# A change to a kernel

A Trainium2 kernel in raw Bass. Each change is traced through the code before it is run; then its result is given, and at the end why.

## The inputs

The reference program's inputs, by name, type and shape:

~~~text
x: float32 [4, 256, 256]
ctx_2048: float32 [4, 256, 256]
itok_BxS_13_99985: int32 [4, 256]
L0_attn_Wq: float32 [256, 256]
L0_attn_Wk: float32 [256, 256]
L0_attn_Wv: float32 [256, 256]
L0_attn_Wo: float32 [256, 256]
L0_xattn_gamma: float32 []
L0_ffn_w_up: float32 [512, 256]
L0_ffn_w_down: float32 [256, 512]
L1_attn_Wq: float32 [256, 32, 64]
L1_attn_bq: float32 [32, 64]
L1_attn_Wk: float32 [256, 8, 64]
L1_attn_bk: float32 [8, 64]
L1_attn_Wv: float32 [256, 8, 64]
L1_attn_bv: float32 [8, 64]
L1_attn_Wo: float32 [32, 64, 256]
L1_attn_bo: float32 [256]
L1_attn_sinks: float32 [32]
L1_ffn_gate_w: float32 [32, 256]
L1_ffn_Wg: float32 [32, 256, 96]
L1_ffn_Wu: float32 [32, 256, 96]
L1_ffn_Wd: float32 [32, 96, 256]
L1_ffn_cWg: float32 [16, 256, 128]
L1_ffn_cWu: float32 [16, 256, 128]
L1_ffn_cWd: float32 [16, 128, 256]
~~~

## The kernel

This version passes the check below. Parts that the changes do not touch are left out, as marked.

~~~python
import numpy as np
import concourse.bass as bass
from concourse import mybir
from contextlib import ExitStack
F32 = mybir.dt.float32
F32R = mybir.dt.float32r
BF16 = mybir.dt.bfloat16
U32 = mybir.dt.uint32
ALU = mybir.AluOpType
ACT = mybir.ActivationFunctionType
AX = mybir.AxisListType
B, S, D = 4, 256, 256
P = 128
NT = B * S // P
KD = D // P
# ... lines 16 to 18 left out
H1, HKV, D1 = 32, 8, 64
NQ1, NKV1 = H1 * D1, HKV * D1
NE, INTER = 32, 96
# ... lines 22 to 24 left out
EPS = 1e-5
# ... lines 26 to 29 left out
def need(eng, sem, value):
    if not (isinstance(value, int) and value <= 0):
        eng.wait_ge(sem, value)
# ... lines 33 to 36 left out
        self.eng, self.sem, self.n = eng, sem, 0
# ... lines 38 to 41 left out
class Store:
    def __init__(self, nc, stack, passing=True):
        self.nc, self.stack, self.passing = nc, stack, passing
    def sb(self, name, shape, dt=F32):
        return self.stack.enter_context(self.nc.sbuf_tensor(name, shape, dt))
    def ps(self, name, shape, dt=F32):
        return self.stack.enter_context(self.nc.psum_tensor(name, shape, dt))
    spent = []
    def sem(self, name):
        sem = self.nc.alloc_semaphore(name)
        if self.passing:
            Store.spent.append(sem)
        return sem
# ... lines 55 to 58 left out
def spread(pool, KM, keys, heads):
    shape = [P, KM.shape[1], S]
    return pool.tensor_tensor(KM, keys.unsqueeze(1).to_broadcast(shape),
                              heads.unsqueeze(2).to_broadcast(shape), ALU.mult)
def attention(nc, consts, name, units, stage_q, stage_k, stage_v, out_of, *, width, pairs, mask=None, causal=False,
              scale=1.0, sinks_of=None):
    NB = units // 2
    with ExitStack() as stack:
        st = Store(nc, stack)
# ... lines 68 to 70 left out
        KM = st.sb(name + "_KM", [P, 2, nk, S])
# ... lines 72 to 74 left out
        PT = st.sb(name + "_PT", [P, 2, 4, 2, P])
# ... lines 76 to 82 left out
        psT = st.ps(name + "_psT", [P, 4, 2, P])
        psO = st.ps(name + "_psO", [P, 2, 512])
# ... lines 85 to 95 left out
        turned = st.sem(name + "_turned")
# ... lines 97 to 101 left out
        stored = st.sem(name + "_stored")
        ident = consts["ident"]
        block = stack.enter_context(nc.Block())
        def keys(u):
# ... lines 106 to 188 left out
        def _(act):
            def body(k, u, I):
# ... lines 191 to 203 left out
                if current(I):
# ... lines 205 to 207 left out
                    for h in range(4):
                        src = Sm[:, u % 2, h, 0:n] if mask is not None else psS[:, u % 2, h, 0:n]
# ... lines 210 to 217 left out
        def _(dve):
            for w in range(2):
                stage_q(Qs[:, w], w, w, 0).then_inc(staged_q, 1)
            def body(k, u, I):
# ... lines 222 to 241 left out
                if current(I):
# ... lines 243 to 246 left out
                    else:
                        sinks, negs = sinks_of(2 * I + u // 2, u // 2, I)
# ... lines 249 to 265 left out
                if lags(k, u, I, 4):
                    v = u
                    dve.wait_ge(mixed, k - 3)
                    src = psO[:, v % 2, 0:2 * P].rearrange("p (j q) -> p j q", j=2) if pairs else psO[:, v % 2, 0:P]
# ... lines 270 to 276 left out
        self.groups, self.rows, self.q, self.k, self.v, self.out, self.merged = groups, rows, q, k, v, out, merged
def head_attention(nc, c, name, heads, *, mask=None, scale=1.0, sinks=None, new_sinks=()):
# ... lines 279 to 281 left out
    with ExitStack() as stack:
        st = Store(nc, stack)
# ... lines 284 to 286 left out
        PT = st.sb(name + "_PT", [P, 2, 2048])
# ... lines 288 to 292 left out
        psT = st.ps(name + "_psT", [P, 2, 2, S])
        psO = st.ps(name + "_psO", [P, 2, 512])
# ... lines 295 to 301 left out
        turned = st.sem(name + "_turned")
# ... lines 303 to 305 left out
        stored = st.sem(name + "_stored")
        block = stack.enter_context(nc.Block())
        def turned_to(g, n):
            if heads.merged:
                kept = PT[:, g % 2, :].rearrange("p (h k j q) -> p h k j q", h=2, k=2, j=2)
# ... lines 311 to 313 left out
        def _(pe):
# ... lines 315 to 326 left out
            def turn(t):
                pe.wait_ge(normed, t + 1)
                for u in range(2):
                    if u == 0:
                        need(pe, copied_a, t)
                    else:
                        need(pe, copied_v, t)
                    for qt in range(2):
                        for kt in range(2):
                            last = nc.tensor.transpose(psT[:, u, kt, qt * P:(qt + 1) * P],
                                                       Pr[:, t % 4, 2 * u + qt, kt * P:(kt + 1) * P], c["ident"])
                    last.then_inc(turned, 1)
            def mix(g, kt):
# ... lines 340 to 343 left out
                if heads.merged:
                    kept = PT[:, g % 2, :].rearrange("p (h k n) -> p h k n", h=2, k=2)
# ... lines 346 to 363 left out
        def _(dve):
            def peak(t):
# ... lines 366 to 374 left out
                else:
# ... lines 376 to 380 left out
                    nc.vector.tensor_scalar(nm[:, t % 2, :], mx[:, t % 2, :], -scale, None,
                                            ALU.mult).then_inc(maxed, 4)
            def invert(t):
                dve.wait_ge(expd, 4 * t + 4)
                need(dve, normed, t - 1)
                nc.vector.reciprocal(rd[:, t % 2, :], den[:, t % 2, :]).then_inc(recip, 1)
            def keep(t):
                dve.wait_ge(turned, 2 * t + 2)
                need(dve, mixed, t // 2 - 1)
# ... lines 390 to 396 stand in the diff
                if t < slots:
                    peak(t)
                if 0 <= t - LT < slots:
                    keep(t - LT)
                if t - LT - 4 >= 0 and (t - LT) % 2 == 0:
                    store((t - LT - 4) // 2)
        @block.scalar
        def _(act):
            def exps(t):
                need(act, turned, 2 * (t - 3))
                need(act, recip, t - 1)
                if sinks is not None:
                    act.wait_ge(sunk, sum(1 for s in new_sinks if s <= t))
                for n in range(4):
                    act.wait_ge(maxed, 4 * t + n + 1)
                    src = Sm[:, t % 2, n, 0:width] if mask is not None else psS[:, 2 * (t % 2) + n // 2, n % 2, :]
# ... lines 413 to 415 left out
            def keep(t):
                act.wait_ge(turned, 2 * t + 1)
                need(act, mixed, t // 2 - 1)
                nc.scalar.activation(turned_to(t // 2, 2 * (t % 2)), psT[:, 0, :, :],
                                     ACT.Copy).then_inc(copied_a, 1)
# ... lines 421 to 426 left out
        def _(pool):
            def sink(t):
                need(pool, expd, 4 * (t - 1))
                first = sinks(t // 2, 2 * (t % 2), 2)
                pool.tensor_copy(Sm[:, t % 2, :, S].rearrange("p (u t) -> p u t", u=2),
                                 first.unsqueeze(2).to_broadcast([P, 2, 2])).then_inc(sunk, 1)
            def norm(t):
                pool.wait_ge(recip, t + 1)
                p = Pr[:, t % 4, :, 0:S]
                pool.tensor_tensor(p, p, rd[:, t % 2, :].unsqueeze(2).to_broadcast([P, 4, S]),
                                   ALU.mult).then_inc(normed, 1)
# ... lines 438 to 452 left out
        self.eps = consts["eps"]
# ... lines 454 to 459 left out
    def stat(self, t, last=None):
# ... lines 461 to 492 left out
def project_0(nc, c, XT, W0, QT, KT, V, WU, WD, ternary, loads):
    with ExitStack() as stack:
        st = Store(nc, stack)
        ps = st.ps("p0_ps", [P, 8, 512])
        T1 = st.sb("p0_T1", [P, 2, 512])
        T2 = st.sb("p0_T2", [P, 2, 512])
        made = st.sem("p0_made")
        rot = st.sem("p0_rot")
        roped = st.sem("p0_roped")
        v_made = st.sem("p0_v_made")
        v_kept = st.sem("p0_v_kept")
# ... lines 504 to 509 left out
        block = stack.enter_context(nc.Block())
        jobs = [(a, half, n) for a in range(2) for half in range(KD) for n in range(2)]
# ... lines 512 to 535 left out
        def _(dve):
            flat = [WU.rearrange("p k n -> p (k n)"), WD.rearrange("p k n -> p (k n)")]
# ... lines 538 to 565 left out
        def _(pool):
            for i, (a, half, n) in enumerate(jobs):
                pool.wait_ge(rot, 2 * (i + 1))
                out = (QT, KT)[a].rearrange("p (b h) s -> p b h s", h=KD)[:, 2 * n:2 * n + 2, half, :]
                pool.tensor_tensor(out, T1[:, i % 2, :].rearrange("p (b s) -> p b s", b=2),
                                   T2[:, i % 2, :].rearrange("p (b s) -> p b s", b=2),
                                   ALU.add).then_inc(roped, 1)
        @block.scalar
        def _(act):
            for t in range(NT):
                act.wait_ge(v_made, t + 1)
                out = V.rearrange("p (b g) k c -> p b g k c", g=4)[:, t // 2, :, t % 2, :]
                nc.scalar.activation(out, ps[:, 4 + t % 4, 0:D].rearrange("p (g c) -> p g c", g=4),
                                     ACT.Copy).then_inc(v_kept, 1)
def output_norm(nc, c, name, X, product, tiles_in=None):
    with ExitStack() as stack:
        st = Store(nc, stack)
        ps = st.ps(name + "_ps", [P, 4, 512])
        ln = Norm(nc, c, st, name)
        made = st.sem(name + "_made")
        taken = st.sem(name + "_taken")
        block = stack.enter_context(nc.Block())
        @block.tensor
        def _(pe):
            for t in range(NT):
                need(pe, taken, t - 3)
                product(pe, ps[:, t % 4, 0:D], t).then_inc(made, 1)
        @block.vector
        def _(dve):
            ln.begin(dve)
            for t in range(NT):
                dve.wait_ge(made, t + 1)
                nc.vector.tensor_tensor(ln.R[:, t, :], ps[:, t % 4, 0:D], X[:, t, :],
                                        ALU.add).then_inc(taken, 1)
                dve.wait_ge(taken, t + 1)
                ln.stat(t)
            ln.apply(dve, X)
        @block.scalar
        def _(act):
            ln.root(act)
def cross_norm(nc, c, X, Y, gamma):
    with ExitStack() as stack:
        st = Store(nc, stack)
        ln = Norm(nc, c, st, "lx")
        block = stack.enter_context(nc.Block())
        @block.vector
        def _(dve):
            ln.begin(dve)
            for t in range(NT):
                last = nc.vector.scalar_tensor_tensor(
                    out=ln.R[:, t, :], in0=Y[:, t, :], scalar=gamma[:, 0:1], in1=X[:, t, :],
                    op0=ALU.mult, op1=ALU.add)
            ln.chain.link(last)
            ln.stats_of(range(NT))
            ln.apply(dve, X)
        @block.scalar
        def _(act):
            ln.root(act)
def feed_forward_0(nc, c, X, HAD, ternary, loads):
    with ExitStack() as stack:
        st = Store(nc, stack)
        TU, TD, wsc = ternary.TU, ternary.TD, ternary.scale
        xt = st.sb("ff_xt", [P, KD, P])
# ... lines 629 to 636 left out
        full = st.sb("ff_full", [P, 2, 4, P])
# ... lines 638 to 645 left out
        psX = st.ps("ff_psX", [P, 512])
# ... lines 647 to 657 left out
        ident, identb = c["ident"], c["identb"]
# ... lines 659 to 665 left out
        block = stack.enter_context(nc.Block())
# ... lines 667 to 726 left out
        def _(act):
# ... lines 728 to 748 left out
            def keep_h(t):
                act.wait_ge(s["hT"], t + 1)
                need(act, s["rot2"], t)
                nc.scalar.activation(hT[:, :, :], psH[:, :, :], ACT.Copy).then_inc(s["hTc"], 1)
            def keep_rot2(t):
                act.wait_ge(s["rot2"], t + 1)
                need(act, s["mixed"], t - 1)
                nc.scalar.activation(z[:, t % 2], psR2.rearrange("p (b n) -> p b n", b=4),
                                     ACT.Copy).then_inc(s["rot2c"], 1)
            def round2(t):
                act.wait_ge(s["q2"], t + 1)
                need(act, s["q2T"], t)
                nc.scalar.activation(q2b[:, :], q2[:, :], ACT.Copy, bias=-MAGIC).then_inc(s["q2b"], 1)
            def keep_q2(t):
                act.wait_ge(s["q2T"], t + 1)
                need(act, s["down"], t)
                nc.scalar.activation(q2T[:, :, :], psQ2[:, 0:I0].rearrange("p (k t) -> p k t", k=4),
                                     ACT.Copy).then_inc(s["q2Tc"], 1)
# ... lines 767 to 770 left out
        def _(pool):
            link = Chain(pool, s["pool"]).link
            def mix(t):
                pool.wait_ge(s["rot2c"], t + 1)
                need(pool, s["mixed"], t)
                r = t % 2
                pool.tensor_tensor(half[:, 0::2, :], z[:, r, 0::2, :], z[:, r, 1::2, :], ALU.add)
                link(pool.tensor_tensor(half[:, 1::2, :], z[:, r, 0::2, :], z[:, r, 1::2, :], ALU.subtract))
                need(pool, s["q2"], t - 1)
                pool.tensor_tensor(full[:, r, 0:2, :], half[:, 0:2, :], half[:, 2:4, :], ALU.add)
                pool.tensor_tensor(full[:, r, 2:4, :], half[:, 0:2, :], half[:, 2:4, :],
                                   ALU.subtract).then_inc(s["mixed"], 1)
            for t in range(NT):
                mix(t)
        @block.vector
        def _(dve):
            ln.begin(dve)
            link = ln.chain.link
            def quantise(jobs):
# ... lines 790 to 805 left out
                each(lambda i, t, src, out, norm, done: nc.vector.tensor_scalar(
                    out, out, -127.0, MAGIC, ALU.max, ALU.add).then_inc(s[done], 1))
            def quantise_both(time):
                jobs = []
                if 0 <= time - 6 < NT:
                    dve.wait_ge(s["mixed"], time - 5)
                    need(dve, s["q2b"], time - 6)
                    jobs.append((1, time - 6, full[:, (time - 6) % 2].rearrange("p b n -> p (b n)"), q2[:, :], rd1, "q2"))
                if 0 <= time - 1 < NT:
                    dve.wait_ge(s["rot"], time)
                    need(dve, s["q1b"], time - 1)
                    jobs.append((0, time - 1, psR[:, 0:D], q1[:, :], rd0, "q1"))
                if jobs:
                    quantise(jobs)
            def take(t):
                dve.wait_ge(s["down"], t + 1)
                nc.vector.scalar_tensor_tensor(out=ln.R[:, t, :], in0=psY[:, 0:D],
                                               scalar=dq[:, 1, t:t + 1], in1=X[:, t, :],
                                               op0=ALU.mult, op1=ALU.add).then_inc(s["taken"], 1)
                dve.wait_ge(s["taken"], t + 1)
                ln.stat(t)
            for time in range(NT + 8):
                quantise_both(time)
# ... lines 829 to 974 stand in the diff
        E = B
        tf = st.sb("te_tf", [P, NT])
        ge = st.sb("te_ge", [P, E + 1, NT])
        own = st.sb("te_own", [P, E, NT])
        xt = st.sb("te_xt", [P, KD, P])
        h = st.sb("te_h", [P, D])
# ... lines 981 to 983 left out
        psX = st.ps("te_psX", [P, 512])
        psH = st.ps("te_psH", [P, E, D])
        psA = st.ps("te_psA", [P, 512])
        psY = st.ps("te_psY", [P, E, D])
        psL = st.ps("te_psL", [P, 512])
        turned = (psX, psA)
# ... lines 990 to 992 left out
        s = {n: st.sem("te_" + n) for n in ("xT", "xt", "h", "picked", "sg", "a", "aT", "at", "down", "taken",
                                           "zT", "zt", "logits")}
        in_rows = st.sem("te_in_rows")
        block = stack.enter_context(nc.Block())
        @block.sync
        def _(sp):
            sp.wait_ge(ln.normed, NT)
            sp.dma_start(rows.rearrange("(t p) d -> p t d", p=P), X[:]).then_inc(in_rows, 16)
            sp.wait_ge(in_rows, 16)
        @block.tensor
        def _(pe):
            pe.wait_ge(loads["ctxT"], 16)
            def x_turn(t):
# ... lines 1006 to 1009 left out
                last.then_inc(s["xT"], 1)
# ... lines 1011 to 1017 left out
            def up(t):
                pe.wait_ge(s["xt"], t + 1)
                need(pe, s["picked"], t)
                by_experts(psH, xt).then_inc(s["h"], 1)
# ... lines 1022 to 1028 left out
            def down(t):
                pe.wait_ge(s["at"], t + 1)
# ... lines 1031 to 1040 left out
            def logit(t):
                pe.wait_ge(s["zt"], t + 1)
                if t == 0:
                    pe.wait_ge(loads["gate"], 16)
# ... lines 1045 to 1113 left out
def route(nc, c, tiles):
    with ExitStack() as stack:
        st = Store(nc, stack)
# ... lines 1117 to 1125 left out
        before = st.sb("ro_before", [P, P], BF16)
        ones = st.sb("ro_ones", [P, P], BF16)
        full = st.sb("ro_full", [P, NE])
# ... lines 1129 to 1146 left out
        block = stack.enter_context(nc.Block())
# ... lines 1148 to 1174 left out
        def _(act):
            nc.scalar.activation(before[:, :], c["before"], ACT.Copy)
            nc.scalar.activation(ones[:, :], c["ones"], ACT.Copy).then_inc(s["bf16"], 1)
            act.wait_ge(s["shift"], 1)
            for t in range(NT):
                nc.scalar.activation(ex[:, t, :], lg[:, t, :], ACT.Exp, bias=nmx[:, t:t + 1])
        @block.gpsimd
        def _(pool):
            for k in range(TOPK):
                which = slice(k * NT, (k + 1) * NT)
                pool.wait_ge(s["located"], k + 1)
                pool.tensor_tensor(in_tile[:, which, :], in_tile[:, which, :].bitcast(F32),
                                   c["pairs"][:, which].unsqueeze(2).to_broadcast([P, NT, NTILE]),
                                   ALU.mult).then_inc(s["numbered"], 1)
# ... lines 1189 to 1261 left out
LAG = 6
# ... lines 1263 to 1273 left out
def experts(nc, c, tiles, W, rows, pairs, loads):
    NB = NTILE // 4
    with ExitStack() as stack:
        st = Store(nc, stack)
        xg = st.sb("ex_xg", [P, 4, D])
        xt = st.sb("ex_xt", [P, 2, KD, P])
# ... lines 1280 to 1285 left out
        psX = st.ps("ex_psX", [P, 2, 512])
# ... lines 1287 to 1297 left out
        block = stack.enter_context(nc.Block())
# ... lines 1299 to 1312 left out
        def _(pool):
# ... lines 1314 to 1323 left out
            def body(k, u, I):
# ... lines 1325 to 1337 left out
                late = lagging(k, u, I, LAG)
# ... lines 1339 to 1354 left out
        def _(pe):
            held = []
            def body(k, u, I):
# ... lines 1358 to 1373 left out
                if one:
                    j, v, J = one
                    e, ch = expert_of(1)
# ... lines 1377 to 1400 left out
                if three:
                    j, v, J = three
                    e, ch = expert_of(3)
# ... lines 1404 to 1440 left out
        def _(dve):
            dve.wait_ge(s["padded"], 1)
            def body(k, u, I):
                one = lagging(k, u, I, 1)
                if one:
# ... lines 1446 to 1450 left out
                    nc.vector.scalar_tensor_tensor(out=a[:, v % 2, 1, :],
                                                   in0=psG[:, v % 2, 2 * INTER + CINTER:2 * (INTER + CINTER)],
                                                   scalar=SMALL_SCALE, in1=sg[:, v % 2, INTER:],
                                                   op0=ALU.mult, op1=ALU.mult).then_inc(s["acted"], 1)
# ... lines 1455 to 1470 left out
def combine(nc, c, X, tiles, pairs, out):
    with ExitStack() as stack:
        st = Store(nc, stack)
# ... lines 1474 to 1484 left out
        block = stack.enter_context(nc.Block())
        @block.sync
        def _(sp):
            for t in range(0, NT):
                sp.dma_start(G[:, t], view[t]).then_inc(came[t], 16)
            for n in range(2):
                sp.wait_ge(ln.normed, 4 * n + 4)
                sp.dma_start(out[4 * n:4 * n + 4].rearrange("t p d -> p t d"),
                             Z[:, 4 * n:4 * n + 4, :]).then_inc(written, 16)
            sp.wait_ge(written, 32)
        @block.scalar
        def _(act):
            for t in by_pool:
                act.wait_ge(came[t], 16)
                for k in range(TOPK):
                    last = nc.scalar.activation(G[:, t, k, :], G[:, t, k, :], ACT.Copy,
                                                scale=tiles.weight[:, k, t:t + 1])
                last.then_inc(scaled, 1)
            ln.root(act)
        @block.gpsimd
        def _(pool):
            link = Chain(pool, order).link
            for n, t in enumerate(by_pool):
                pool.wait_ge(scaled, n + 1)
                for k in range(TOPK):
                    last = pool.tensor_tensor(ln.R[:, t, :], X[:, t, :] if k == 0 else ln.R[:, t, :],
                                              G[:, t, k, :], ALU.add)
                    if k < TOPK - 1:
                        link(last)
                last.then_inc(summed, 1)
        @block.vector
        def _(dve):
            ln.begin(dve)
            for group in by_vector:
                for t in group:
                    dve.wait_ge(came[t], 16)
                for k in range(TOPK):
                    for t in group:
                        last = nc.vector.scalar_tensor_tensor(
                            out=ln.R[:, t, :], in0=G[:, t, k, :], scalar=tiles.weight[:, k, t:t + 1],
                            in1=X[:, t, :] if k == 0 else ln.R[:, t, :], op0=ALU.mult, op1=ALU.add)
                    ln.chain.link(last)
                for t in group:
                    ln.stat(t, last=False)
            for n, t in enumerate(by_pool):
                dve.wait_ge(summed, n + 1)
# ... lines 1531 to 1538 stand in the diff
        Store.spent.clear()
        top = Store(nc, stack, passing=False)
        X = top.sb("X", [P, NT, D])
        TB = top.sb("table", [P, sum(TABLE.values())])
        identb = top.sb("identb", [P, P], BF16)
        CT = top.sb("CT", [P, B, KD, D])
        TOK = top.sb("TOK", [P, NT], mybir.dt.int32)
        GM = top.sb("GM", [P, 1])
        loads = {n: top.sem("load_" + n) for n in (
            "x", "xT0", "xT1", "w0q", "w0k", "w0v", "consts", "ctx", "ctxT", "tok", "gamma", "wo0", "wff", "had", "w1",
            "bias1", "wo1", "sinks", "bo1", "gate", "w_in", "c_in", "w_out", "c_out")}
        rows = nc.dram_tensor("rows", (NT * P, D), F32, kind="Internal").ap()
        pairs = nc.dram_tensor("pairs", (TOPK * NT * P, D), F32, kind="Internal").ap()
        c, at = {}, 0
        for n, width in TABLE.items():
            c[n] = TB[:, at:at + width]
# ... lines 1555 to 1562 stand in the diff
        ea = Store(nc, early)
        W1 = ea.sb("W1", [P, KD, NQ1 + 2 * NKV1])
        BO1 = ea.sb("BO1", [P, D])
        SK = ea.sb("SK", [P, H1])
        WO1 = W1.rearrange("p k n -> p (k n)")[:, 0:2 * HKV * D].rearrange("p (v o) -> p v o", o=D)
        with ExitStack() as layer0:
            l0 = Store(nc, layer0)
            CTX = l0.sb("CTX", [P, NT, D])
            WO0 = l0.sb("WO0", [P, 4, D])
            WU = l0.sb("WU", [P, KD, I0])
            WD = l0.sb("WD", [P, I0 // P, D])
            HAD = l0.sb("HAD", [P, KD, D])
            ternary = Ternary(l0)
            with ExitStack() as attn0:
                a0 = Store(nc, attn0)
                XT = a0.sb("XT", [P, KD, B * S])
                W0 = a0.sb("W0", [P, 5, KD, D])
                QT = a0.sb("QT", [P, B * KD, S])
                KT = a0.sb("KT", [P, B * KD, S])
                V = a0.sb("V", [P, 16, 2, 64])
                AT = a0.sb("AT", [P, 16, S])
                with nc.Block() as block:
                    @block.sync
                    def _(sp):
                        xTs = xT.rearrange("(k p) s -> p k s", p=P)
                        for n in range(2):
                            sp.dma_start(XT[:, :, n * 512:(n + 1) * 512],
                                         xTs[:, :, n * 512:(n + 1) * 512]).then_inc(loads["xT%d" % n], 16)
                        sp.dma_start(TB[:], table).then_inc(loads["consts"], 16)
                        sp.dma_start(X[:], x.rearrange("t p d -> p t d")).then_inc(loads["x"], 16)
                        sp.dma_start(WO0[:], wo0.rearrange("g p o -> p g o")).then_inc(loads["wo0"], 16)
                        sp.dma_start(WU[:], wu.rearrange("(k p) o -> p k o", p=P)).then_inc(loads["wff"], 16)
                        sp.dma_start(WD[:], wd.rearrange("(k p) o -> p k o", p=P)).then_inc(loads["wff"], 16)
                        sp.dma_start(HAD[:], had.rearrange("(k p) o -> p k o", p=P)).then_inc(loads["had"], 16)
                    @block.scalar
                    def _(act):
                        for n, m in (("q", slice(0, 2)), ("k", slice(2, 4)), ("v", slice(4, 5))):
                            act.dma_start(W0[:, m], w0[m].rearrange("m (k p) o -> p m k o", p=P)
                                          ).then_inc(loads["w0" + n], 16)
                        act.dma_start(CTX[:], ctx.rearrange("t p d -> p t d")).then_inc(loads["ctx"], 16)
                        act.dma_start(CT[:], ctxT.rearrange("b (k p) s -> p (b k) s", p=P)).then_inc(loads["ctxT"], 16)
                        act.dma_start(TOK[:], tok).then_inc(loads["tok"], 16)
                        act.dma_start(GM[:], gamma.to_broadcast([P, 1])).then_inc(loads["gamma"], 16)
                        act.dma_start(W1[:], w1.rearrange("(k p) o -> p k o", p=P)).then_inc(loads["w1"], 16)
                        act.dma_start(SK[:], sinks.to_broadcast([P, H1])).then_inc(loads["sinks"], 16)
                        act.dma_start(BO1[:], bo1.to_broadcast([P, D])).then_inc(loads["bo1"], 16)
# ... lines 1609 to 1620 left out
                def product0(pe, out, t):
                    if t == 0:
                        pe.wait_ge(loads["wo0"], 16)
# ... lines 1624 to 1629 left out
                    def _(dve):
                        dve.wait_ge(loads["x"], 16)
                        nc.vector.tensor_copy(identb[:], c["ident"])
                output_norm(nc, c, "o0", X, product0)
            with ExitStack() as attnx:
                ax = Store(nc, attnx)
                Y = ax.sb("Y", [P, NT, D])
                with nc.Block() as block:
                    @block.tensor
                    def _(pe):
                        pe.wait_ge(loads["ctx"], 16)
                        pe.wait_ge(loads["ctxT"], 16)
                head_attention(nc, c, "ax", Heads(
                    8, DX, lambda g, n, qt: X[n * DX:(n + 1) * DX, g, qt * P:(qt + 1) * P],
                    lambda g, n: CTX[n * DX:(n + 1) * DX, g, :],
                    lambda g, n, kt: CT[:, g // 2, kt, (g % 2) * P + n * DX:(g % 2) * P + (n + 1) * DX],
                    lambda g: Y[:, g, :], merged=False), scale=INV_SQRT32)
                with nc.Block() as block:
                    @block.vector
                    def _(dve):
                        dve.wait_ge(loads["gamma"], 16)
                cross_norm(nc, c, X, Y, GM)
            feed_forward_0(nc, c, X, HAD, ternary, loads)
        recycle(nc)
# ... lines 1654 to 1669 stand in the diff
                    sp.dma_start(WO1, wo1.rearrange("(v p) o -> p v o", p=P)).then_inc(loads["wo1"], 16)
                @block.vector
                def _(dve):
                    dve.wait_ge(loads["sinks"], 16)
                    nc.vector.tensor_scalar(NSK[:], SK[:], -1.0, None, ALU.mult)
            def sinks_of(g, n, count):
# ... lines 1676 to 1684 stand in the diff
                @block.vector
                def _(dve):
                    dve.wait_ge(loads["bo1"], 16)
                    for t in range(NT):
                        nc.vector.tensor_tensor(X[:, t, :], X[:, t, :], BO1[:], ALU.add)
            def product1(pe, out, t):
                if t == 0:
# ... lines 1692 to 1698 stand in the diff
        early.close()
        tiles = Tiles(top)
        with ExitStack() as moe:
            m = Store(nc, moe)
            W = Weights(m)
            GW = m.sb("GW", [P, KD, NE])
            with nc.Block() as block:
                @block.sync
                def _(sp):
                    sp.dma_start(GW[:], gate.rearrange("(k p) e -> p k e", p=P)).then_inc(loads["gate"], 16)
                    sp.dma_start(W.w_in[:], w_in).then_inc(loads["w_in"], 16)
                    sp.dma_start(W.c_in[:], c_in).then_inc(loads["c_in"], 16)
                    sp.dma_start(W.w_out[0:INTER], w_out).then_inc(loads["w_out"], 16)
                    sp.dma_start(W.c_out[:], c_out).then_inc(loads["c_out"], 16)
# ... lines 1713 to 1716 left out
def constants():
    f = np.float32
    part = np.arange(P)
    inv0 = f(1.0) / f(10000.0) ** (np.arange(0, DK0, 2, dtype=f) / f(DK0))
    ang0 = np.outer(np.arange(S, dtype=f), inv0).astype(f)
    row = (part % DK0) // 2
    sign = np.where(part % 2 == 0, -1.0, 1.0).astype(f)[:, None]
# ... lines 1724 to 1731 stand in the diff
        ident=np.eye(P), ones=np.ones((P, P)), hm=part[:, None] // DK0 == np.arange(8),
        hx=part[:, None] // DX == np.arange(4), pm=part[:, None] // D1 == np.arange(2),
        slots=np.tile(np.arange(P), (P, 1)), before=part[:, None] < part,
# ... lines 1735 to 1741 stand in the diff
        had = np.block([[had, had], [had, -had]])
    return np.ascontiguousarray(table), np.ascontiguousarray(had.astype(f))
def arrays_of(inputs):
    g = {n: np.asarray(a) for n, a in inputs.items()}
    x, ctx = g["x"], g["ctx_2048"]
    swap = np.arange(D) ^ 1
    wq, wk, wv = g["L0_attn_Wq"], g["L0_attn_Wk"], g["L0_attn_Wv"]
# ... lines 1749 to 1754 stand in the diff
        x=x.reshape(NT, P, D), xT=x.reshape(B * S, D).T, ctx=ctx.reshape(NT, P, D),
# ... lines 1756 to 1764 stand in the diff
        w_out=g["L1_ffn_Wd"].transpose(1, 0, 2),
        c_in=tiled(np.concatenate([g["L1_ffn_cWg"], g["L1_ffn_cWu"]], axis=2)),
        c_out=g["L1_ffn_cWd"].transpose(1, 0, 2), table=table)
def kernel(**inputs):
    import concourse.bacc as bacc
    from concourse.bass_utils import run_bass_kernel_spmd
    nc = bacc.Bacc("TRN2", target_bir_lowering=False, num_devices=1)
    arrays, args = {}, []
    for name, a in arrays_of(inputs).items():
        a = np.ascontiguousarray(a)
        arrays["in_" + name] = a
        args.append(nc.dram_tensor("in_" + name, a.shape, mybir.dt.from_np(a.dtype), kind="ExternalInput").ap())
    out = nc.dram_tensor("out_0", (NT, P, D), F32, kind="ExternalOutput").ap()
    decoder(nc, *args, out)
    r = run_bass_kernel_spmd(nc, [arrays], core_ids=[0])
    return r.results[0]["out_0"].reshape(B, S, D)
~~~

## The check

Each version is built for the chip and then run in the instruction-level simulator with its race detector on. The run must end, and the outputs must be finite and agree with the reference within bounds. A version can fail by a data race, a semaphore race, a deadlock, NaN or inf, wrong values, a read of memory that it has not written, or a refusal by the build. The simulator fills memory that was never written with NaN and refuses most reads of bytes that still belong to an earlier tile.

## Change 1, to the kernel above

~~~diff
--- before.py
+++ after.py
@@ -390,7 +390,8 @@
                 nc.vector.tensor_copy(turned_to(t // 2, 2 * (t % 2) + 1), psT[:, 1, :, :]).then_inc(copied_v, 1)
             def store(g):
                 dve.wait_ge(mixed, g + 1)
-                nc.vector.tensor_copy(heads.out(g), psO[:, g % 2, 0:512 if heads.merged else S]).then_inc(stored, 1)
+                src = psO[:, g % 2, :].rearrange("p (j s) -> p j s", j=2) if heads.merged else psO[:, g % 2, 0:S]
+                nc.vector.tensor_copy(heads.out(g), src).then_inc(stored, 1)
             for t in range(slots + LT + 3):
                 if 0 <= t - 1 < slots:
                     invert(t - 1)
@@ -829,146 +830,127 @@
                 if time >= 8:
                     take(time - 8)
             ln.apply(dve, X)
-def project_1(nc, c, X, W1, BIAS, QT, KT, V, loads):
-    CH = (NQ1 + 2 * NKV1) // 512
+def project_1(nc, c, X, W1, BQK, BV, QT, KT, V, loads):
+    PAIRS1 = HKV // 4 + HKV
     with ExitStack() as stack:
         st = Store(nc, stack)
-        xt = st.sb("p1_xt", [P, 2, KD, P])
-        qs = st.sb("p1_qs", [P, 2, 512])
-        T1 = st.sb("p1_T1", [P, 2, 512])
-        T2 = st.sb("p1_T2", [P, 2, 512])
-        qr = st.sb("p1_qr", [P, 2, 1024])
-        ps = st.ps("p1_ps", [P, 2, 512])
-        psX = st.ps("p1_psX", [P, 512])
-        psT = st.ps("p1_psT", [P, 2, 2, 512])
+        XT = st.sb("p1_XT", [P, KD, NT * P])
+        T = st.sb("p1_T", [P, 2, 4, 512])
+        E = st.sb("p1_E", [P, 3, 2, 512])
+        ps = st.ps("p1_ps", [P, 3, 2, 512])
+        psX = st.ps("p1_psX", [P, KD, 2 * P])
+        psV = st.ps("p1_psV", [P, 512])
         xT = st.sem("p1_xT")
         xk = st.sem("p1_xk")
         made = st.sem("p1_made")
-        biased = st.sem("p1_biased")
-        cosd = st.sem("p1_cosd")
-        sind = st.sem("p1_sind")
+        turned = st.sem("p1_turned")
         roped = st.sem("p1_roped")
-        turned = st.sem("p1_turned")
-        kept = st.sem("p1_kept")
+        moved_e = st.sem("p1_moved_e")
+        moved_o = st.sem("p1_moved_o")
+        v_made = st.sem("p1_v_made")
+        v_kept = st.sem("p1_v_kept")
         block = stack.enter_context(nc.Block())
-        chunks = [(t, ch) for t in range(NT) for ch in range(CH)]
-        rotary = [(t, ch) for t, ch in chunks if ch < CH - 1]
-        seq = {tc: i for i, tc in enumerate(rotary)}
-        w_of = lambda kv, t: kv * B + t // 2
+        jobs = [(n, g) for n in range(2) for g in range(PAIRS1)]
+        keys = HKV // 4
+        v_after = {2: 0, 5: 1, 8: 2, 12: 3}
+        def copies(g):
+            return 8 if g < keys else 4
+        landed = [0]
+        for n, g in jobs:
+            landed.append(landed[-1] + 16 * copies(g))
+        def homes(n, g, e):
+            for h in range(4):
+                if g < keys:
+                    for r in range(2):
+                        yield h, KT[r * D1 + e * 32:r * D1 + (e + 1) * 32, 4 * g + h, 2 * n:2 * n + 2, :]
+                else:
+                    at = (h % 2) * D1 + e * 32
+                    yield h, QT[at:at + 32, g - keys, h // 2, 2 * n:2 * n + 2, :]
+        def move(queue, e, sem):
+            for i, (n, g) in enumerate(jobs):
+                queue.wait_ge(roped, 2 * i + 1 + e)
+                for h, home in homes(n, g, e):
+                    queue.dma_start(home, E[32 * h:32 * h + 32, i % 3, e, :].rearrange("p (b s) -> p b s", b=2)
+                                    ).then_inc(sem, 16)
+        @block.sync
+        def _(sp):
+            move(sp, 0, moved_e)
+            sp.wait_ge(moved_e, landed[-1])
+            sp.wait_ge(moved_o, landed[-1])
         @block.tensor
         def _(pe):
+            def turn_x(r):
+                need(pe, xk, r)
+                for k in range(KD):
+                    for t in range(2):
+                        last = nc.tensor.transpose(psX[:, k, t * P:(t + 1) * P],
+                                                   X[:, 2 * r + t, k * P:(k + 1) * P], c["ident"][:, :])
+                last.then_inc(xT, 1)
+            def values(t):
+                pe.wait_ge(xk, t // 2 + 1)
+                need(pe, v_kept, t)
+                for k in range(KD):
+                    last = nc.tensor.matmul(psV[:, :], XT[:, k, t * P:(t + 1) * P],
+                                            W1[:, k, PAIRS1 * 2 * P:PAIRS1 * 2 * P + NKV1],
+                                            start=(k == 0), stop=(k == KD - 1))
+                last.then_inc(v_made, 1)
+            turn_x(0)
+            turn_x(1)
             pe.wait_ge(loads["w1"], 16)
-            def turn_x(t):
-                need(pe, xk, t)
-                for k in range(KD):
-                    last = nc.tensor.transpose(psX[:, k * P:(k + 1) * P],
-                                               X[:, t, k * P:(k + 1) * P], c["ident"][:, :])
-                last.then_inc(xT, 1)
-            def turn(r):
-                t, ch = rotary[r]
-                pe.wait_ge(roped, r + 1)
-                need(pe, kept, r - 1)
-                for j in range(4 if ch < 4 else 8):
-                    last = nc.tensor.transpose(psT[:, r % 2, j // 4, (j % 4) * P:(j % 4 + 1) * P],
-                                               qr[:, r % 2, j * P:(j + 1) * P], c["ident"][:, :])
-                last.then_inc(turned, 1)
-            turn_x(0)
-            late = []
-            for i, (t, ch) in enumerate(chunks):
-                if ch == 0:
-                    pe.wait_ge(xk, t + 1)
-                need(pe, biased, i - 1)
-                for k in range(KD):
-                    last = nc.tensor.matmul(ps[:, i % 2, :], xt[:, t % 2, k, :],
-                                            W1[:, k, ch * 512:(ch + 1) * 512],
-                                            start=(k == 0), stop=(k == KD - 1))
-                last.then_inc(made, 1)
-                if ch == 2 and t + 1 < NT:
-                    turn_x(t + 1)
-                if (t, ch) in seq:
-                    late.append(seq[(t, ch)])
-                if len(late) > 2:
-                    turn(late.pop(0))
-            for r in late:
-                turn(r)
+            for i, (n, g) in enumerate(jobs):
+                if i in (1, 3):
+                    turn_x(2 + i // 2)
+                pe.wait_ge(xk, 2 * n + 2)
+                need(pe, turned, i - 2)
+                for e in range(2):
+                    for k in range(KD):
+                        last = nc.tensor.matmul(ps[:, i % 3, e, :], W1[:, k, (2 * g + e) * P:(2 * g + e + 1) * P],
+                                                XT[:, k, n * 512:(n + 1) * 512],
+                                                start=(k == 0), stop=(k == KD - 1))
+                    last.then_inc(made, 1)
+                if i in v_after:
+                    values(v_after[i])
+            for t in range(len(v_after), NT):
+                values(t)
         @block.scalar
         def _(act):
-            def keep_x(t):
-                act.wait_ge(xT, t + 1)
-                need(act, made, (t - 1) * CH)
-                nc.scalar.activation(xt[:, t % 2, :, :], psX[:, 0:D].rearrange("p (k t) -> p k t", k=KD),
-                                     ACT.Copy).then_inc(xk, 1)
-            keep_x(0)
-            for r, (t, ch) in enumerate(rotary):
-                if ch == 2 and t + 1 < NT:
-                    keep_x(t + 1)
-                act.wait_ge(turned, r + 1)
-                at = slice((t % 2) * P, (t % 2 + 1) * P)
-                if ch < 4:
-                    for kv in range(2):
-                        last = nc.scalar.activation(
-                            QT[:, w_of(2 * ch + kv, t), :, at],
-                            psT[:, r % 2, 0, kv * D:(kv + 1) * D].rearrange("p (j t) -> p j t", j=2),
-                            ACT.Copy)
-                else:
-                    dst = KT.rearrange("p (v b) s -> p v b s", b=B)[:, :, t // 2, at]
-                    last = nc.scalar.activation(dst, psT[:, r % 2, :, :].rearrange(
-                        "p a (j t) -> p (a j) t", j=4), ACT.Copy)
-                last.then_inc(kept, 1)
+            for r in range(4):
+                act.wait_ge(xT, r + 1)
+                nc.scalar.activation(XT[:, :, 2 * r * P:(2 * r + 2) * P], psX[:, :, :], ACT.Copy).then_inc(xk, 1)
+            move(act, 1, moved_o)
         @block.vector
         def _(dve):
-            def sum_up(r):
-                t, ch = rotary[r]
-                dve.wait_ge(sind, r + 1)
-                dve.wait_ge(cosd, r + 1)
-                need(dve, turned, r - 1)
-                if ch < 4:
-                    nc.vector.tensor_tensor(qr[:, r % 2, 0:512], T1[:, r % 2, :], T2[:, r % 2, :],
-                                            ALU.add).then_inc(roped, 1)
-                else:
-                    dup = qr[:, r % 2, :].rearrange("p (v a d) -> p v a d", v=HKV, a=2)
-                    for a in range(2):
-                        last = nc.vector.tensor_tensor(
-                            dup[:, :, a, :], T1[:, r % 2, :].rearrange("p (v d) -> p v d", v=HKV),
-                            T2[:, r % 2, :].rearrange("p (v d) -> p v d", v=HKV), ALU.add)
-                    last.then_inc(roped, 1)
-            dve.wait_ge(loads["bias1"], 16)
-            for i, (t, ch) in enumerate(chunks):
-                dve.wait_ge(made, i + 1)
-                if ch == CH - 1:
-                    out = V.rearrange("p (v b) k d -> p v b k d", b=B)[:, :, t // 2, t % 2, :]
-                    nc.vector.tensor_tensor(out, ps[:, i % 2, :].rearrange("p (v d) -> p v d", v=HKV),
-                                            BIAS[:, ch * 512:(ch + 1) * 512].rearrange("p (v d) -> p v d", v=HKV),
-                                            ALU.add).then_inc(biased, 1)
-                    continue
-                r = seq[(t, ch)]
-                need(dve, cosd, r - 1)
-                nc.vector.tensor_tensor(qs[:, r % 2, :], ps[:, i % 2, :], BIAS[:, ch * 512:(ch + 1) * 512],
-                                        ALU.add).then_inc(biased, 1)
-                if r > 0:
-                    sum_up(r - 1)
-                dve.wait_ge(biased, i + 1)
-                q = qs[:, r % 2, :].rearrange("p (h j e) -> p h j e", h=8, e=2)
-                o = T2[:, r % 2, :].rearrange("p (h j e) -> p h j e", h=8, e=2)
-                tab = c["sin1"][:, t % 2, :].rearrange("p (j e) -> p j e", e=2)
-                for e in range(2):
-                    last = nc.vector.tensor_tensor(
-                        o[:, :, :, e], q[:, :, :, 1 - e],
-                        tab[:, :, e].unsqueeze(1).to_broadcast([P, 8, 32]), ALU.mult)
-                last.then_inc(sind, 1)
-            sum_up(len(rotary) - 1)
+            def value(t):
+                dve.wait_ge(v_made, t + 1)
+                out = V.rearrange("p (v b) k d -> p v b k d", b=B)[:, :, t // 2, t % 2, :]
+                nc.vector.tensor_tensor(out, psV.rearrange("p (v d) -> p v d", v=HKV),
+                                        BV.rearrange("p (v d) -> p v d", v=HKV), ALU.add).then_inc(v_kept, 1)
+            dve.wait_ge(loads["bias1"], 32)
+            for i, (n, g) in enumerate(jobs):
+                need(dve, roped, 2 * (i - 1))
+                for part, (e, table) in enumerate(((0, "cos1"), (0, "sin1"), (1, "sin1"), (1, "cos1"))):
+                    if part % 2 == 0:
+                        dve.wait_ge(made, 2 * i + e + 1)
+                    last = nc.vector.scalar_tensor_tensor(
+                        out=T[:, i % 2, part, :].rearrange("p (b s) -> p b s", b=2),
+                        in0=ps[:, i % 3, e, :].rearrange("p (b s) -> p b s", b=2),
+                        scalar=BQK[:, 2 * g + e:2 * g + e + 1],
+                        in1=c[table].unsqueeze(1).to_broadcast([P, 2, S]), op0=ALU.add, op1=ALU.mult)
+                last.then_inc(turned, 1)
+                if i in v_after:
+                    value(v_after[i])
+            for t in range(len(v_after), NT):
+                value(t)
         @block.gpsimd
         def _(pool):
-            for i, (t, ch) in enumerate(chunks):
-                if (t, ch) not in seq:
-                    continue
-                r = seq[(t, ch)]
-                pool.wait_ge(biased, i + 1)
-                need(pool, roped, r - 1)
-                pool.tensor_tensor(T1[:, r % 2, :].rearrange("p (h d) -> p h d", h=8),
-                                   qs[:, r % 2, :].rearrange("p (h d) -> p h d", h=8),
-                                   c["cos1"][:, t % 2, :].unsqueeze(1).to_broadcast([P, 8, D1]),
-                                   ALU.mult).then_inc(cosd, 1)
+            for i in range(len(jobs)):
+                pool.wait_ge(turned, i + 1)
+                need(pool, moved_e, landed[max(0, i - 2)])
+                pool.tensor_tensor(E[:, i % 3, 0, :], T[:, i % 2, 0, :], T[:, i % 2, 2, :],
+                                   ALU.subtract).then_inc(roped, 1)
+                need(pool, moved_o, landed[max(0, i - 2)])
+                pool.tensor_tensor(E[:, i % 3, 1, :], T[:, i % 2, 3, :], T[:, i % 2, 1, :],
+                                   ALU.add).then_inc(roped, 1)
 def token_experts(nc, c, X, CT, TOK, GW, tiles, loads, rows):
     with ExitStack() as stack:
         st = Store(nc, stack)
@@ -1531,8 +1513,8 @@
                 ln.stat(t, last=(n == len(by_pool) - 1))
             ln.apply(dve, Z)
 TABLE = dict(ident=P, ones=P, hm=8, hx=4, pm=2, slots=P, before=P, pairs=TOPK * NT, past=1, cos0=S,
-             sin0=S, causal=2 * S, window=2 * S, cos1=2 * D1, sin1=2 * D1, eps=1)
-def decoder(nc, x, xT, ctx, ctxT, tok, w0, wo0, gamma, wu, wd, had, w1, bias1, wo1, bo1, sinks, gate,
+             sin0=S, causal=2 * S, window=2 * S, cos1=S, sin1=S, eps=1)
+def decoder(nc, x, xT, ctx, ctxT, tok, w0, wo0, gamma, wu, wd, had, w1, bqk, bv, wo1, bo1, sinks, gate,
             w_in, w_out, c_in, c_out, table, out):
     stack = ExitStack()
     with stack:
@@ -1555,8 +1537,6 @@
             at += width
         for n in ("causal", "window"):
             c[n] = c[n].rearrange("p (h s) -> p h s", h=2)
-        for n in ("cos1", "sin1"):
-            c[n] = c[n].rearrange("p (h d) -> p h d", h=2)
         c["identb"] = identb
         c["rsqrt512"] = RSQRT512
         early = ExitStack()
@@ -1654,16 +1634,18 @@
         with ExitStack() as layer1:
             l1 = Store(nc, layer1)
             NSK = l1.sb("NSK", [P, H1])
-            QT1 = l1.sb("QT1", [P, 32, 2, S])
-            KT1 = l1.sb("KT1", [P, 32, S])
+            QT1 = l1.sb("QT1", [P, HKV, 2, B, S])
+            KT1 = l1.sb("KT1", [P, HKV, B, S])
             V1 = l1.sb("V1", [P, 32, 2, D1])
             with ExitStack() as proj1:
-                BIAS = Store(nc, proj1).sb("BIAS", [P, NQ1 + 2 * NKV1])
+                BQK = Store(nc, proj1).sb("BQK", [P, 20])
+                BV = Store(nc, proj1).sb("BV", [P, NKV1])
                 with nc.Block() as block:
                     @block.sync
                     def _(sp):
-                        sp.dma_start(BIAS[:], bias1.to_broadcast([P, NQ1 + 2 * NKV1])).then_inc(loads["bias1"], 16)
-                project_1(nc, c, X, W1, BIAS, QT1, KT1, V1, loads)
+                        sp.dma_start(BQK[:], bqk).then_inc(loads["bias1"], 16)
+                        sp.dma_start(BV[:], bv.to_broadcast([P, NKV1])).then_inc(loads["bias1"], 16)
+                project_1(nc, c, X, W1, BQK, BV, QT1, KT1, V1, loads)
             with nc.Block() as block:
                 @block.sync
                 def _(sp):
@@ -1676,9 +1658,10 @@
                 first = (g // B) * 4 + n
                 return NSK[:, first:first + count]
             head_attention(nc, c, "a1", Heads(
-                32, D1, lambda g, n, qt: QT1[(n % 2) * D1:(n % 2 + 1) * D1, g, n // 2, qt * P:(qt + 1) * P],
-                lambda g, n: KT1[(n % 2) * D1:(n % 2 + 1) * D1, g, :], lambda g, h, kt: V1[:, g, kt, :],
-                lambda g: QT1[:, g, :, :].rearrange("p j s -> p (j s)"), merged=True),
+                32, D1, lambda g, n, qt: QT1[(n % 2) * D1:(n % 2 + 1) * D1, g // B, n // 2, g % B,
+                                                         qt * P:(qt + 1) * P],
+                lambda g, n: KT1[(n % 2) * D1:(n % 2 + 1) * D1, g // B, g % B, :], lambda g, h, kt: V1[:, g, kt, :],
+                lambda g: QT1[:, g // B, :, g % B, :], merged=True),
                 mask=c["window"], sinks=sinks_of,
                 new_sinks=[2 * B * kv + j for kv in range(HKV) for j in range(2)])
             with nc.Block() as block:
@@ -1692,7 +1675,7 @@
                     pe.wait_ge(loads["wo1"], 16)
                 for i in range(2 * HKV):
                     last = nc.tensor.matmul(
-                        out, QT1[:, (i // 2) * B + t // 2, i % 2, (t % 2) * P:(t % 2 + 1) * P],
+                        out, QT1[:, i // 2, i % 2, t // 2, (t % 2) * P:(t % 2 + 1) * P],
                         WO1[:, i, :], start=(i == 0), stop=(i == 2 * HKV - 1))
                 return last
             output_norm(nc, c, "o1", X, product1)
@@ -1724,8 +1707,8 @@
     inv1 = f(1.0) / f(150000.0) ** (np.arange(D1 // 2, dtype=f) * f(2.0) / f(D1))
     ang1 = (np.arange(S, dtype=f)[:, None] * inv1[None, :]).astype(f)
     scale1 = f(D1 ** (-0.25))
-    cos1 = np.repeat(np.cos(ang1), 2, axis=-1) * scale1
-    sin1 = np.repeat(np.sin(ang1), 2, axis=-1) * np.tile(np.array([-1, 1], f), D1 // 2) * scale1
+    cos1 = (np.cos(ang1) * scale1).T[part % 32]
+    sin1 = (np.sin(ang1) * scale1).T[part % 32]
     q, k = np.arange(S)[:, None], np.arange(S)[None, :]
     halves = lambda m: m.reshape(2, P, -1).transpose(1, 0, 2).reshape(P, -1)
     values = dict(
@@ -1735,7 +1718,7 @@
         pairs=np.arange(TOPK * NT) * P + part[:, None] + 1,
         past=2 * TOPK * NT * P + 1 + part[:, None], cos0=np.cos(ang0).T[row], sin0=np.sin(ang0).T[row] * sign,
         causal=halves(np.where(k <= q, 0.0, -1e30)), window=halves(np.where(abs(q - k) <= 128, 0.0, -1e30)),
-        cos1=halves(cos1), sin1=halves(sin1), eps=np.full((P, 1), EPS))
+        cos1=cos1, sin1=sin1, eps=np.full((P, 1), EPS))
     table = np.concatenate([np.asarray(values[n], f) for n in TABLE], axis=1)
     had = np.array([[1.0]], f)
     while had.shape[0] < D:
@@ -1749,6 +1732,7 @@
     wo0 = np.zeros((4, 4, 32, D), np.float32)
     wo0[:, :, 0:DK0] = g["L0_attn_Wo"].reshape(4, 4, DK0, D)
     flat = lambda a: a.reshape(D, -1)
+    by_parity = lambda a: a.reshape(a.shape[0], -1, 4, 32, 2).transpose(0, 1, 4, 2, 3).reshape(a.shape[0], -1)
     tiled = lambda a: a.reshape(-1, P, a.shape[2]).transpose(1, 0, 2)
     table, had = constants()
     return dict(
@@ -1756,9 +1740,10 @@
         ctxT=ctx.transpose(0, 2, 1), tok=g["itok_BxS_13_99985"].reshape(NT, P).T,
         w0=np.stack([wq, wq[:, swap], wk, wk[:, swap], wv]), wo0=wo0.reshape(4, P, D),
         gamma=g["L0_xattn_gamma"].reshape(1, 1), wu=g["L0_ffn_w_up"].T, wd=g["L0_ffn_w_down"].T, had=had,
-        w1=np.concatenate([flat(g["L1_attn_Wq"]), flat(g["L1_attn_Wk"]), flat(g["L1_attn_Wv"])], axis=1),
-        bias1=np.concatenate([g["L1_attn_bq"].reshape(-1), g["L1_attn_bk"].reshape(-1),
-                              g["L1_attn_bv"].reshape(-1)]).reshape(1, -1),
+        w1=np.concatenate([by_parity(g["L1_attn_Wk"]), by_parity(g["L1_attn_Wq"]), flat(g["L1_attn_Wv"])], axis=1),
+        bqk=np.concatenate([by_parity(g["L1_attn_bk"][None]), by_parity(g["L1_attn_bq"][None])],
+                           axis=1).reshape(-1, P).T,
+        bv=g["L1_attn_bv"].reshape(1, -1),
         wo1=g["L1_attn_Wo"].reshape(NQ1, D), bo1=g["L1_attn_bo"].reshape(1, D),
         sinks=g["L1_attn_sinks"].reshape(1, H1), gate=g["L1_ffn_gate_w"].T,
         w_in=tiled(np.concatenate([g["L1_ffn_Wg"], g["L1_ffn_Wu"]], axis=2)),
~~~

### Trace

1. The diff, in order.
- `store` in `head_attention`: merged source becomes `[P, 2, 256]` over `psO[:, g % 2, :]`.
- `project_1`: rewritten. SBUF `XT, T, E`; PSUM `ps, psX, psV`; semaphores `xT, xk, made, turned, roped, moved_e, moved_o, v_made, v_kept`; DMAs from `E` to `QT`/`KT` on the sync and scalar queues.
- `TABLE`: `cos1`, `sin1` widths 128 to 256, and their `rearrange` goes.
- `decoder`: `bias1` splits into `bqk`, `bv`; `QT1`, `KT1` become `[P, 8, ...]` with B as its own axis; `BQK`, `BV` both increment `loads["bias1"]`.
- `Heads` lambdas and `product1` are reindexed.
- Host side: `cos1`/`sin1` transposed, `by_parity`, `w1`, `bqk`, `bv`.

2. `store`: destination `QT1[:, g // B, :, g % B, :]` is `[P, 2, 256]`, and the source is 512 fp32 split as j, s. Old storage was `QT1[:, g, j, s]` with g = kv*B + b, so the values map one to one. `product1` reads `QT1[:, i // 2, i % 2, t // 2, ...]`, which is kv, j, b. The shapes and indices agree.

3. PSUM: `ps` is 3*2*512*4 = 12288 bytes, 6 banks; `psX` is 2*256*4 = 2048, 1 bank; `psV` 1 bank. Total is 8 of 8. Each matmul output is 512 fp32 in one bank, and `ps[:, i % 3, e, :]` gives each group its own bank. It fits.

4. SBUF in the projection: X 8192, table 2608*4 = 10432 (if `TOPK` is 4), identb 256, CT 8192, TOK and GM 36, W1 24576, BO1 1024, SK 128, NSK 128, QT1 65536, KT1 32768, V1 16384. That is 167652. Adding XT 8192, T 16384, E 12288, BQK 80, BV 2048 gives 206644, against about 208 KiB. It is about 6 KiB under. The a1 attention total grows by 1024 bytes only, and its tile list is partly left out.

5. PE against ACT. `turn_x(0)`, then `turn_x(1)` with `need(pe, xk, 1)`; ACT loops r = 0..3 on `xT >= r + 1`. At i = 1 `turn_x(2)` needs xk 2; at i = 3 `turn_x(3)` needs xk 3. Job i = 10 (n = 1) needs xk 4, available after `turn_x(3)`. All four `XT` pieces are distinct, so nothing is overwritten. ACT begins `move` only after the four copies, and those depend only on PE up to i = 3, which needs `turned >= 1`. DVE job 0 needs no rope result, so no cycle forms.

6. `ps` slots: job i waits `turned >= i - 2`, meaning job i-3 has been read. At i = 3 turned 1 covers job 0; at i = 19 turned 17 covers job 16. DVE waits `made >= 2i + 1` before parts 0 and 1, and `2i + 2` before 2 and 3. `psV`: `values(t)` waits `v_kept >= t`. `v_after` places values 0..3 at i = 2, 5, 8, 12 on both engines in the same order, with 4..7 at the end. Value 3 uses `xk >= 2`. These close.

7. DVE operands: `in0` PSUM, `in1` SBUF broadcast `[P, 2, 256]`, scalar `BQK` column `[P, 1]`. One PSUM tensor input is legal. Pool reads only T and writes E, both SBUF. `T` slot i % 2 waits `roped >= 2(i - 1)`, covering both adds of job i-2. `BQK` and `BV` share a semaphore, but the wait is the full total 32, which no partial mix can satisfy.

8. Arithmetic: T0 = even*cos, T1 = even*sin, T2 = odd*sin, T3 = odd*cos. E0 = T0 - T2, E1 = T3 + T1, a proper rotation. `by_parity` orders columns (group, parity, 4 heads, 32), so block (2g + e) holds row 32h + j. `part % 32` in the tables selects frequency j. K occupies blocks 0..3, Q blocks 4..19, V columns 2560..3071. `QT` and `KT` both get head dims as e*32 + j, so dot products keep their value. KT gets r = 0, 1 copies, matching `(n % 2) * D1`. Values are right if timing holds.

9. `E` reuse by DMA: has the DMA of job i-3 finished reading slot i % 3 when Pool overwrites it? Pool at job i: `need(pool, moved_e, landed[max(0, i - 2)])`. `landed` is [0, 128, 256, 320, 384, ...]. At i = 2 there is no wait and slot 2 is fresh. At i = 3 the wait is `moved_e >= 128`, meant to be the 8 DMAs of job 0. At i = 4 it is 256; at i = 19 it is landed[17].

10. What orders job 1's DMAs after job 0's completions? The sync queue runs `queue.wait_ge(roped, 2 * i + 1 + e)` and then issues. Job 1 needs only `roped >= 3`, which Pool supplies with no DMA wait for i = 1. So by the time Pool sits at i = 3, jobs 0, 1 and 2 may all be in flight, every one adding 16 to the same `moved_e`. For example seven DMAs of job 0 complete (112) and one of job 1 completes (16): the sum is 128 and the wait passes while one job-0 DMA still reads `E[:, 0, 0, :]`.

11. Could queue order save it? The Trainium skill, in "DMA: Bandwidth & Descriptors", says completion is not FIFO per issuing engine, and that two DMAs in flight sharing one semaphore let a wait pass early; it asks for one semaphore per in-flight slot. Here one semaphore serves three slots with up to 24 copies outstanding. `moved_o` on the scalar queue has the same structure with `2 * i + 2`. Each intermediate threshold can be met by different increments. By contrast `combine` uses `came[t]` per tile, and the loads `xT0`, `xT1` are separate.

12. The final waits: sync waits `moved_e` and `moved_o` for landed[-1] = 1536 each (96 DMAs a side), the full totals, so readers in `head_attention` after the Block are safe. Only the intermediate waits are exposed.

13. Weighing: banks, space, shapes, layout and slot waits among compute engines hold. The fault is the wait on `moved_e`, first at i = 3, reachable by increments of job 1 or 2 in place of job 0. The consequence on memory would be an overwrite of `E` under a DMA read, but the ambiguous wait itself comes first. The forecast is a semaphore race; the remaining doubt is whether the detector treats copies of one queue as completing in order.

Verdict before the run: it fails with a semaphore race (chance of passing: 17 in 100).

### Result

The version failed with a semaphore race.

~~~text
SemaphoreRace: Pool (I-3718) waits for semaphore $129 p1_moved_e >= 128, which can be met by SP (I-3135) (incremented it to 16), SP (I-3136) (incremented it to 32), SP (I-3137) (incremented it to 48), SP (I-3138) (incremented it to 64), SP (I-3139) (incremented it to 80), SP (I-3140) (incremented it to 96), SP (I-3141) (incremented it to 112), SP (I-3142) (incremented it to 128) and also by SP (I-3146) (incremented it to 176), SP (I-3147) (incremented it to 192), SP (I-3148) (incremented it to 208), SP (I-3149) (incremented it to 224), SP (I-3150) (incremented it to 240), SP (I-3151) (incremented it to 256), SP (I-3153) (incremented it to 272), SP (I-3154) (incremented it to 288): on hardware the wait may pass after either.
~~~

## Trying a fix

Step 10 found it: `p1_moved_e >= 128` is Pool's wait at i = 3 for job 0's eight copies. The alternative increments fall in job 1 (176 to 256) and job 2 (272, 288). One semaphore per `E` slot separates them; `moved_o` needs the same.

~~~diff
--- before.py
+++ after.py
@@ -846,6 +846,6 @@
         turned = st.sem("p1_turned")
         roped = st.sem("p1_roped")
-        moved_e = st.sem("p1_moved_e")
-        moved_o = st.sem("p1_moved_o")
+        moved_e = [st.sem("p1_moved_e%d" % r) for r in range(3)]
+        moved_o = [st.sem("p1_moved_o%d" % r) for r in range(3)]
         v_made = st.sem("p1_v_made")
         v_kept = st.sem("p1_v_kept")
@@ -856,7 +856,7 @@
         def copies(g):
             return 8 if g < keys else 4
-        landed = [0]
-        for n, g in jobs:
-            landed.append(landed[-1] + 16 * copies(g))
+        landed = []
+        for i, (n, g) in enumerate(jobs):
+            landed.append((landed[i - 3] if i >= 3 else 0) + 16 * copies(g))
         def homes(n, g, e):
             for h in range(4):
@@ -872,10 +872,11 @@
                 for h, home in homes(n, g, e):
                     queue.dma_start(home, E[32 * h:32 * h + 32, i % 3, e, :].rearrange("p (b s) -> p b s", b=2)
-                                    ).then_inc(sem, 16)
+                                    ).then_inc(sem[i % 3], 16)
         @block.sync
         def _(sp):
             move(sp, 0, moved_e)
-            sp.wait_ge(moved_e, landed[-1])
-            sp.wait_ge(moved_o, landed[-1])
+            for i in range(len(jobs) - 3, len(jobs)):
+                sp.wait_ge(moved_e[i % 3], landed[i])
+                sp.wait_ge(moved_o[i % 3], landed[i])
         @block.tensor
         def _(pe):
@@ -946,8 +947,8 @@
             for i in range(len(jobs)):
                 pool.wait_ge(turned, i + 1)
-                need(pool, moved_e, landed[max(0, i - 2)])
+                need(pool, moved_e[i % 3], landed[i - 3] if i >= 3 else 0)
                 pool.tensor_tensor(E[:, i % 3, 0, :], T[:, i % 2, 0, :], T[:, i % 2, 2, :],
                                    ALU.subtract).then_inc(roped, 1)
-                need(pool, moved_o, landed[max(0, i - 2)])
+                need(pool, moved_o[i % 3], landed[i - 3] if i >= 3 else 0)
                 pool.tensor_tensor(E[:, i % 3, 1, :], T[:, i % 2, 3, :], T[:, i % 2, 1, :],
                                    ALU.add).then_inc(roped, 1)
~~~

On each slot's semaphore, job i can add only after Pool's wait for job i - 3, because its copies wait for `roped` from the add behind that wait. The final totals are 512, 576 and 448, together 1536 a side. Four more semaphores are allocated out of the 256 on the core, of which some are reserved, with no more memory. The remaining risk is that count, or a fault in a later block that the first one hid. Chance of passing: 83 in 100.

The patched version passed the check.

The pass confirms that the separate counts satisfy the check and that the four added semaphores fit; the patched version was not run on a chip. It cures the fault: each intermediate total now belongs to one slot of `E`. Copies of three jobs can still be in flight, and nothing of the change is given up. The `moved_o` half is the same slip by the code, but no run tested it alone.

## Why change 1 failed

The rule is the Trainium skill's, on its DMA page: completion is not FIFO per issuing engine, so each in-flight slot needs its own semaphore. Before the change `project_1` issued no DMA: its rotating buffers were guarded by counts such as `roped` and `kept`, each raised by one compute engine.

A chip could be harmed too: Pool may overwrite `E[:, 0, 0, :]` under a copy still reading it, corrupting `KT` (not run).

The trace in hindsight. The forecast was right, by the real cause. Steps 9 and 10 decided it. Step 10's example in whole copies does not hold on a chip: by the Trainium skill's DMA page each of these copies, 32 partitions wide, runs on 16 DMA engines that each add their own +1. Within one ring a later copy's write, its +1 included, comes after an earlier copy's reads, so job 1's copy cannot complete while a job-0 copy still reads. A chip reaches the mixed total through engines that run ahead while another lags, so the step's conclusion that the wait can pass early holds. Step 11 is false in "up to 24 copies outstanding": jobs 0, 1 and 2 issue 8 + 8 + 4 = 20 a side, and no three consecutive jobs give more. Step 5 is loose in one clause: `turn_x(3)` stands before job 3's wait for `turned >= 1`, so the four `XT` copies need no `turned` at all; its conclusion that no cycle forms holds. Step 4 takes `TOPK` as 4 and leaves the a1 tile list open; both rest on left-out lines. The result settles step 13's doubt for this wait: the checker does not treat the increments that copies of one queue make on the shared semaphore as landing in order. The patched version's pass showed no second fault behind the first.

To carry over. When DMA copies from or into a rotating buffer share one completion semaphore, check whether a later slot's copies can be issued before the waited slot's have landed; if they can, an intermediate total does not prove that slot free.
